# A change to a kernel

A Trainium2 kernel in raw Bass. Each change is traced through the code before it is run; then its result is given, and at the end why.

## The kernel

This version passes the check below. Parts that the changes do not touch are left out, as marked.

~~~python
from contextlib import ExitStack
from concourse import bass, mybir
F32 = mybir.dt.float32
F32R = mybir.dt.float32r
I8 = mybir.dt.int8
ALU = mybir.AluOpType
ACT = mybir.ActivationFunctionType
AX = mybir.AxisListType
P = 128
# ... lines 10 to 15 stand in the diff
G = 1024
FF = 2048
NT = B * T // P
DC = D // P
FC = FF // P
HALF = 512
EPS = 1e-5
SCALE = float(D) ** -0.5
# ... lines 24 to 32 left out
def perceiver_kernel(nc, x, ctx, wq, wk, wv, woT, bo, wgT, bg, freq, damp, phase, coup, woutT, bout, w1T, w2T, b2,
                     small, out):
    st = ExitStack()
    with st:
        def sb(name, shape, dt=F32):
            return st.enter_context(nc.sbuf_tensor(name, shape, dt))
        def sem(name):
            return st.enter_context(nc.semaphore(name))
        def region(*layouts):
            def words(layout):
                total = 0
                for _, shape, dt in layout:
                    n = 1 if dt != I8 else 0.25
                    for s in shape[1:]:
                        n *= s
                    total += n
                return total
            largest = max(layouts, key=words)
            made = []
            for layout in layouts:
                if layout is largest:
                    made.append(None)
                    continue
                with ExitStack() as short:
                    made.append([short.enter_context(nc.sbuf_tensor(*t)) for t in layout])
            made[layouts.index(largest)] = [sb(*t) for t in largest]
            return made
        def f(ap):
            return ap.bitcast(F32)
# ... lines 62 to 64 left out
        (w1t, w2t), (wvraw, woraw) = region(
            [("w1t", [P, DC, FF], I8), ("w2t", [P, FC, D], I8)],
            [("wvraw", [P, DC, D], F32), ("woraw", [P, DC, D], F32)])
# ... lines 68 to 74 left out
        ident = sb("ident", [P, P])
        ones = sb("ones", [P, 1])
# ... lines 77 to 85 left out
        b1c = sb("b1c", [P, FC])
        bqg = sb("bqg", [P, 2, DC])
# ... lines 88 to 93 left out
        rinv = sb("rinv", [P, NT])
        bqk = sb("bqk", [P, DC])
# ... lines 96 to 117 stand in the diff
            [("mt", [P, 4, S], F32), ("wk_hi", [P, DC, D], F32R)],
            [("wgq_hi", [P, DC, D], F32R)],
            [("wout_hi", [P, DC, D], F32R), ("wout_lo", [P, DC, D], F32R)])
        (wkraw, wqraw), (qT,), (wgg_hi, wgg_lo) = region(
            [("wkraw", [P, DC, D], F32), ("wqraw", [P, DC, D], F32)],
            [("qT", [P, DC, B * T], F32)],
            [("wgg_hi", [P, DC, D], F32R), ("wgg_lo", [P, DC, D], F32R)])
        ((wvo_hi, wvo_lo, s_t, work, prob, at, amsb, amt_hi, amt_lo),
# ... lines 126 to 132 stand in the diff
            [("k_raw", [P, NT, D], F32), ("v_raw", [P, NT, D], F32)],
            [("dep_hi", [P, NT, D], F32R), ("dep_lo", [P, NT, D], F32R),
             ("bkb", [P, D], F32), ("bvb", [P, D], F32), ("bias_o", [P, D], F32)],
            [("cvt_hi", [P, 2, D], F32R), ("cvt_lo", [P, 2, D], F32R), ("gate", [P, 2, D], F32),
# ... lines 137 to 150 stand in the diff
        consts, par_in, tpos_ok = sem("consts"), sem("par_in"), sem("tpos_ok")
        ln_stats, ln_var, ln_rstd, ln_ready, xn_turned, xt_hi_ok, xt_lo_ok = map(sem, (
            "ln_stats", "ln_var", "ln_rstd", "ln_ready", "xn_turned", "xt_hi_ok", "xt_lo_ok"))
        m1_ps, m1_hi_ok, m1_lo_ok, wvo_ps, wvo_hi_ok, wvo_lo_ok = map(sem, (
            "m1_ps", "m1_hi_ok", "m1_lo_ok", "wvo_ps", "wvo_hi_ok", "wvo_lo_ok"))
        sums_ok, sumq_ok, qbias_ps, qbias_ok, u_ps, ctok_sum, ctok_ok, xbias_ps, xbias_ok, xres_ok = map(sem, (
            "sums_ok", "sumq_ok", "qbias_ps", "qbias_ok", "u_ps", "ctok_sum", "ctok_ok", "xbias_ps", "xbias_ok",
# ... lines 158 to 168 stand in the diff
            "prob_turned", "at_ok", "am_ps", "am_ok", "amt_ps", "amt_hi_ok", "amt_lo_ok",
            "att_ps", "x1_ok"))
        wg_hi_ok, wg_lo_ok = ([sem(f"wg_{part}_ok{n}") for n in range(4)] for part in ("hi", "lo"))
        k_ps, v_ps, kb_ok, kact_ok, kfeat_ok, vb_ok, dep_ok, dep_hi_ok, dep_lo_ok = map(sem, (
            "k_ps", "v_ps", "kb_ok", "kact_ok", "kfeat_ok", "vb_ok", "dep_ok", "dep_hi_ok", "dep_lo_ok"))
        wq_ps, qact_ok, qf_ok, wg_ps, gate_ok, qg_ok = map(sem, (
            "wq_ps", "qact_ok", "qf_ok", "wg_ps", "gate_ok", "qg_ok"))
        conv_odd_ok = sem("conv_odd_ok")
        toe_zero, toe_in, lag_ok, conv_ps, conv_ok, conv_turned, cvt_hi_ok, cvt_lo_ok, mixed, wave_ok, \
            wave_hi_ok, wave_lo_ok = map(sem, (
                "toe_zero", "toe_in", "lag_ok", "conv_ps", "conv_ok", "conv_turned", "cvt_hi_ok", "cvt_lo_ok",
                "mixed", "wave_ok", "wave_hi_ok", "wave_lo_ok"))
        wout_hi_ok, wout_lo_ok, bout_ok, out_ps, x2_ok, b2_ok = map(sem, (
            "wout_hi_ok", "wout_lo_ok", "bout_ok", "out_ps", "x2_ok", "b2_ok"))
        w1s_ok, w2s_ok, up_ps, gelu_ok, g_hi_ok, g_lo_ok, down_used, last_down, final_ok = map(sem, (
# ... lines 184 to 186 left out
        def rows(w):
            return w.rearrange("(c p) n -> p c n", p=P)
        def dep_view(buf, h):
            return buf[:, :, :].rearrange("p n (c h e) -> p n c h e", c=DC, h=H)[:, :, :, h, :]
        def token(t):
            return slice(t * P, t * P + P)
# ... lines 193 to 195 left out
            return bank[(4, 5, 6, 7, 6, 7, 6, 7)[t]]
        def q_piece(n):
# ... lines 198 to 212 stand in the diff
            return xn[:, 1 if t == 7 else 0, :]
# ... lines 214 to 218 left out
            return xn6[:, t, :] if t < NT - 2 else xn[:, t - NT + 2, :]
# ... lines 220 to 231 stand in the diff
            def first_loads(o):
                sp.dma_start(wqraw[:, o, :], rows(wq)[:, o, :]).then_inc(wqk_in[o], 16)
                sp.dma_start(wkraw[:, o, :], rows(wk)[:, o, :]).then_inc(wqk_in[o], 16)
                if o == 0:
                    sp.dma_start(cols[:, :, :], small[0]).then_inc(small_in, 16)
# ... lines 237 to 240 left out
            def abs_load(k):
                if k >= 3:
# ... lines 243 to 280 stand in the diff
            sp.dma_start(bias_o[:, :], bout.partition_broadcast(P)).then_inc(bout_in, 16)
            for k in range(2 * DC):
                if k < 3:
                    sp.wait_ge(wg_lo_ok[k + 1], DC)
                else:
                    sp.wait_ge(tern_ok, k - 2)
# ... lines 287 to 289 left out
            for m, part in enumerate((toe_hi, toe_lo)):
                shifted = bass.AP(tensor=lags.tensor, offset=m * H * 2 * T, ap=[[1, T], [2 * T, H], [1, T]])
# ... lines 292 to 297 stand in the diff
            for t in range(NT):
# ... lines 299 to 302 left out
        def _(pool):
            steps = [0]
            def link(ins):
                steps[0] += 1
                ins.then_inc(pool_step, 1)
# ... lines 308 to 313 left out
            pool.memset(ones[:, :], 1.0).then_inc(consts, 1)
# ... lines 315 to 358 left out
            for n in range(2 * DC):
# ... lines 360 to 362 left out
                pool.tensor_tensor(qfT[:, c, tokens], qfT[:, c, tokens], gate[:, n % 2, :], ALU.mult).then_inc(qg_ok, 1)
# ... lines 364 to 384 left out
        def _(act):
# ... lines 386 to 389 left out
            def xt_part(n, t, src):
                act.wait_ge(xn_turned, n + 1)
                act.activation(xt_hi[:, :, token(t)], src[:, :].rearrange("p (c n) -> p c n", c=DC),
                               ACT.Copy).then_inc(xt_hi_ok, 1)
# ... lines 394 to 396 left out
            act.activation(cpl[0:H, :], cpl[0:H, :], ACT.Exp, bias=nmax[0:H, :], scale=1.0,
# ... lines 398 to 404 stand in the diff
            def first_tiles(ts):
# ... lines 406 to 410 left out
            def q_part(n):
                d, h = q_piece(n)
                act.wait_ge(q_ps, n + 1)
                act.activation(qT[:, d, half(h)], q_bank(n)[:, :], ACT.Identity, bias=qbias[:, d:d + 1],
                               scale=1.0).then_inc(q_ok, 1)
# ... lines 416 to 446 left out
            q_part(6)
# ... lines 448 to 459 stand in the diff
                    act.wait_ge(exp_ok, p)
# ... lines 461 to 463 left out
                act.activation(s_t[:, :], bank[2][:, :], ACT.Identity, bias=ctok[:, p:p + 1],
                               scale=1.0).then_inc(scores_ok, 1)
# ... lines 466 to 470 left out
            def at_part(p):
                act.wait_ge(prob_turned, p + 1)
                if p:
                    act.wait_ge(am_ps, p)
                act.activation(at[:, :, :, :], bank[4][:, :].rearrange("p (c b n) -> p b c n", c=SC, b=2),
                               ACT.Copy).then_inc(at_ok, 1)
            def am_part(p):
                act.wait_ge(am_ps, p + 1)
                if p:
                    act.wait_ge(amt_ps, p)
                act.activation(amsb[:, :], bank[5][:, :], ACT.Copy).then_inc(am_ok, 1)
            def amt_hi_part(p):
# ... lines 483 to 485 left out
                act.activation(amt_hi[:, :], bank[7][:, :], ACT.Copy).then_inc(amt_hi_ok, 1)
            def ln2_apply(t):
                if t == 7:
                    act.wait_ge(xres_ok, NT)
                elif t:
                    act.wait_ge(xn_turned, NT + t)
                ln_apply(NT + t, t, ln2_xn(t))
            for i in range(NT):
                if i == 1:
                    wvo_hi_part(2)
# ... lines 496 to 503 stand in the diff
                    xt_part(NT + i - 3, i - 3, ln2_bank(i - 3))
# ... lines 505 to 507 left out
                if i == 1:
# ... lines 509 to 518 stand in the diff
                    ln2_apply(i - 2)
# ... lines 520 to 525 left out
            split_hi(1, wv_hi, 0, DC // 2)
# ... lines 527 to 529 left out
            act.wait_ge(scored, DC * NT)
# ... lines 531 to 536 left out
            ln2_apply(7)
# ... lines 538 to 544 stand in the diff
                if t >= 2:
# ... lines 546 to 555 left out
                act.activation(dep_hi[:, t, :], xn[:, t % 2, :], ACT.Copy).then_inc(dep_hi_ok, 1)
            act.wait_ge(wg_lo_ok[2], DC)
            act.wait_ge(wg_lo_ok[3], DC)
# ... lines 559 to 564 stand in the diff
                if n < 2:
# ... lines 566 to 568 left out
                act.activation(xn[:, n % 2, :], bank[4 + n % 4][:, :], ACT.Exp, bias=bqg[:, 0, c:c + 1],
                               scale=1.0).then_inc(qact_ok, 1)
            act.wait_ge(tern_ok, 8)
            for h in range(0, H, 2):
                act.wait_ge(conv_ps, h + 1)
                act.activation(dep_view(conv, h), bank[h % 4][:, 0:256].rearrange("p (n c e) -> p n c e", n=NT, c=DC),
                               ACT.Copy).then_inc(conv_ok, 1)
# ... lines 576 to 580 left out
            for n in range(2 * DC + 1):
                if n < 2 * DC:
# ... lines 583 to 586 left out
                    act.activation(gate[:, n % 2, :], bank[6 + n % 2][:, :], ACT.Sigmoid, bias=bqg[:, 1, c:c + 1],
# ... lines 588 to 591 left out
                    act.activation(cvt_hi[:, n % 2, :], bank[n % 2][:, :], ACT.Copy).then_inc(cvt_hi_ok, 1)
# ... lines 593 to 598 stand in the diff
                    act.wait_ge(wq_ps, 2 * DC)
                    act.activation(wout_hi[:, :, :], woutraw[:, :, :], ACT.Copy).then_inc(wout_hi_ok, 1)
                if n == 2 * DC - 1:
                    act.wait_ge(rinv_ok, NT)
                    act.activation(rsum[:, :], ones[:, :], ACT.Gelu)
# ... lines 604 to 620 left out
        def _(dve):
            steps = [0]
            def link(ins):
                steps[0] += 1
                ins.then_inc(dve_step, 1)
# ... lines 626 to 636 left out
            def xt_lo_part(n, t, src):
                dve.wait_ge(xt_hi_ok, n + 1)
                dve.tensor_tensor(xt_lo[:, :, token(t)], src[:, :].rearrange("p (c n) -> p c n", c=DC),
# ... lines 640 to 647 stand in the diff
                    dve.wait_ge(x_in[t // 2], 16)
# ... lines 649 to 652 left out
            def row_sum(to, raw, col, o):
                scale = cols[:, col, o:o + 1]
                if o == 0:
                    return dve.tensor_scalar(to[:, :], raw[:, o, :], scale, None, ALU.mult)
                return dve.scalar_tensor_tensor(out=to[:, :], in0=raw[:, o, :], scalar=scale, in1=to[:, :],
                                                op0=ALU.mult, op1=ALU.add)
            def sumk_part(o):
# ... lines 660 to 665 stand in the diff
            dve.wait_ge(par_in, 64)
# ... lines 667 to 677 left out
            for o in range(DC):
                row_sum(sum_q, wqraw, 1, o).then_inc(sumq_ok, 1)
# ... lines 680 to 761 left out
            def wvo_lo_part(d):
                dve.wait_ge(wvo_hi_ok, d + 1)
                dve.tensor_tensor(wvo_lo[:, d, :], wvo_bank(d)[:, :], f(wvo_hi[:, d, :]),
                                  ALU.subtract).then_inc(wvo_lo_ok, 1)
            def scales():
                dve.wait_ge(abssum_ps, 1)
                spread = bank[5][0:H, T:2 * T]
                dve.tensor_copy(lag_hi[0:H, :], spread).then_inc(lag_ok, 1)
                dve.wait_ge(lag_ok, 1)
                dve.tensor_tensor(lag_lo[0:H, :], spread, f(lag_hi[0:H, :]), ALU.subtract).then_inc(lag_ok, 1)
                link(dve.tensor_reduce(winv[:, 0:2], bank[5][:, 0:2 * DC].rearrange("p (n k) -> p n k", n=2), AX.X,
                                       ALU.add))
                link(dve.tensor_scalar(winv[:, 0:2], winv[:, 0:2], 1.0 / (FF * D), 1e-8, ALU.mult, ALU.max))
                dve.reciprocal(winv[:, 2:4], winv[:, 0:2]).then_inc(scale_ok, 1)
# ... lines 776 to 787 stand in the diff
                dve.wait_ge(att_ps, p + 1)
                dve.wait_ge(rinv_ok, p + 1)
                dve.scalar_tensor_tensor(out=resid[:, p, :], in0=bank[6][:, :], scalar=rinv[:, p:p + 1],
                                         in1=resid[:, p, :], op0=ALU.mult, op1=ALU.add).then_inc(x1_ok, 1)
            def ln2_stats(t):
                dve.wait_ge(x1_ok, t + 1)
                layer_stats(NT + t, t)
            def top8(p, k):
                src = work if k else s_t
                if k:
                    dve.wait_ge(topk, 8 * p + 2 * k)
                else:
                    dve.wait_ge(scores_ok, p + 1)
                    if p:
                        dve.wait_ge(topk, 8 * p)
                dve.max(mx8[:, k, :], src[:, :]).then_inc(topk, 1)
                dve.wait_ge(topk, 8 * p + 2 * k + 1)
                if k == 0:
                    dve.tensor_scalar(nmax[:, :], mx8[:, 0, 0:1], -SCALE, None, ALU.mult).then_inc(nmax_ok, 1)
                dve.match_replace(work[:, :], mx8[:, k, :], src[:, :], GONE).then_inc(topk, 1)
            def kept_part(p):
                dve.wait_ge(exp_ok, p + 1)
                dve.wait_ge(topk, 8 * p + 8)
                dve.scalar_tensor_tensor(out=prob[:, :], in0=work[:, :], scalar=GONE, in1=prob[:, :],
                                         op0=ALU.is_equal, op1=ALU.mult, accum_out=rsum[:, :]).then_inc(kept_ok, 1)
            def rinv_part(p):
                dve.wait_ge(kept_ok, p + 1)
                dve.reciprocal(rinv[:, p:p + 1], rsum[:, :]).then_inc(rinv_ok, 1)
# ... lines 816 to 843 stand in the diff
                if i >= 2:
                    add_att(i - 2)
# ... lines 846 to 855 stand in the diff
            amt_lo_part(6)
            xt_lo_part(NT + 5, 5, ln2_bank(5))
            rinv_part(7)
            split_lo(1, wv_lo, wv_hi)
            dve.wait_ge(am_ps, NT)
            split_lo(2, wgq_lo, wgq_hi)
# ... lines 862 to 868 left out
            def deposit(t):
                dve.wait_ge(dep_hi_ok, t + 1)
                dve.tensor_tensor(dep_lo[:, t, :], xn[:, t % 2, :], f(dep_hi[:, t, :]),
                                  ALU.subtract).then_inc(dep_lo_ok, 1)
# ... lines 873 to 947 left out
            for n in range(2 * FC):
# ... lines 949 to 953 left out
                dve.tensor_tensor(g_lo[:, n % 2, :], g32[:, n % 2, :], f(g_hi[:, n % 2, :]),
                                  ALU.subtract).then_inc(g_lo_ok, 1)
# ... lines 956 to 966 left out
        def _(pe):
# ... lines 968 to 971 left out
            def turn(to, tile):
                for c in range(DC):
                    ins = pe.transpose(to[:, token(c)], tile[:, token(c)], ident[:, :])
                return ins
            def m1_step(o):
                pe.wait_ge(wqk_in[o], 32)
                for e in range(DC):
                    ins = pe.matmul(bank[e][:, :], wqraw[:, o, token(e)], wkraw[:, o, :], start=(o == 0),
                                    stop=(o == DC - 1))
                    if o == DC - 1:
                        ins.then_inc(m1_ps, 1)
# ... lines 983 to 989 left out
            pe.wait_ge(consts, 4)
# ... lines 991 to 1000 stand in the diff
                d, h = q_piece(n)
                if h:
                    pe.wait_ge(xt_lo_ok, NT)
                if n >= 4:
# ... lines 1005 to 1011 stand in the diff
            turn_first(4)
# ... lines 1013 to 1022 left out
            def coupling():
                pe.wait_ge(cpr_ok, 2)
                pe.wait_ge(xt_lo_ok, 7)
                pe.matmul(bank[6][:, 0:H], cpr[0:H, :], ident[0:H, 0:H], start=True, stop=True).then_inc(coup_ps, 1)
            def x_bias():
                pe.wait_ge(sums_ok, 2 * DC)
# ... lines 1029 to 1036 left out
            def totals():
                pe.wait_ge(abs_ok, 2 * DC)
                pe.wait_ge(wvo_lo_ok, 2)
# ... lines 1040 to 1043 left out
            def wvo_step(d, vs):
                if vs[0] == 0:
                    if d == 0:
                        pe.wait_ge(wo_in, 16)
                        pe.wait_ge(wv_in, 16)
                        pe.wait_ge(norm_ok, 1)
# ... lines 1050 to 1056 stand in the diff
                    ins = pe.matmul(wvo_bank(d)[:, :], wvraw[:, v, token(d)], woraw[:, v, :], start=(v == 0),
                                    stop=(v == DC - 1))
                if vs[-1] == DC - 1:
                    ins.then_inc(wvo_ps, 1)
# ... lines 1061 to 1068 left out
            def k_product(t, ds):
                if ds[0] == 0:
                    pe.wait_ge(xt_lo_ok, NT + t + 1)
                    if t == 1:
                        pe.wait_ge(scores_ok, NT)
                    if t >= 2:
                        pe.wait_ge(kb_ok, t - 1)
                for d in ds:
                    if t == 0:
                        pe.wait_ge(wg_lo_ok[0], d + 1)
                    ins = three(bank[2 * (t % 2)][:, :], xt_hi[:, d, token(t)], xt_lo[:, d, token(t)], wk_hi[:, d, :],
                                wk_lo[:, d, :], d == 0, d == DC - 1)
                if ds[-1] == DC - 1:
                    ins.then_inc(k_ps, 1)
            def v_product(t):
# ... lines 1084 to 1087 left out
                for d in range(DC):
                    if t == 0:
                        pe.wait_ge(wg_lo_ok[1], d + 1)
                    ins = three(bank[2 * (t % 2) + 1][:, :], xt_hi[:, d, token(t)], xt_lo[:, d, token(t)],
# ... lines 1092 to 1139 stand in the diff
                if pair == 0:
                    pe.wait_ge(lag_ok, 2)
                    pe.wait_ge(scale_ok, 1)
                else:
                    pe.wait_ge(am_ok, pair)
                for c in range(SC):
                    for par in range(2):
                        ins = pe.matmul(bank[5][par * T:par * T + T, :], at[:, par, c, :],
                                        ctx_tile(2 * pair + par)[:, c, :], start=(c == 0), stop=(c == SC - 1))
# ... lines 1149 to 1164 stand in the diff
                    ins = three(bank[6][:, :], amt_hi[:, token(d)], amt_lo[:, token(d)], wvo_hi[:, d, :],
                                wvo_lo[:, d, :], d == 0, d == DC - 1)
                ins.then_inc(att_ps, 1)
            def turn_prob(pair):
                pe.wait_ge(kept_ok, pair + 1)
                if pair:
                    pe.wait_ge(at_ok, pair)
                else:
                    pe.wait_ge(wvo_lo_ok, DC)
                if pair >= 2:
                    pe.wait_ge(xt_lo_ok, NT + min(pair - 1, 5))
                turn(bank[4], prob).then_inc(prob_turned, 1)
            def ln2_turn(t):
                pe.wait_ge(ln_ready, NT + t + 1)
# ... lines 1179 to 1185 stand in the diff
                    pe.wait_ge(am_ok, NT)
# ... lines 1187 to 1194 stand in the diff
                    ln2_turn(i - 3)
                score(i, 0)
                score(i, 1)
                if i >= 2:
                    project(i - 2)
                if i == 0:
                    wvo_step(0, whole)
# ... lines 1202 to 1209 stand in the diff
                score(i, 3)
                if i >= 1:
# ... lines 1212 to 1235 left out
            def features(to, hi, lo, n):
                c, tokens = piece(n)
                for d in range(DC):
                    ins = three(to, hi[:, d, token(c)], lo[:, d, token(c)], xt_hi[:, d, tokens], xt_lo[:, d, tokens],
# ... lines 1240 to 1248 left out
            for h in range(H):
                if h >= 4:
                    pe.wait_ge(conv_odd_ok if h % 2 else conv_ok, h // 2 - 1)
                to = bank[h % 4][:, 0:NT * HD].rearrange("p (n c e) -> p n c e", n=NT, c=DC)
                three(to, toe_hi[:, h, :], toe_lo[:, h, :], dep_view(dep_hi, h), dep_view(dep_lo, h), True,
                      True).then_inc(conv_ps, 1)
            def wave_out(t):
# ... lines 1256 to 1262 left out
                for c in range(DC):
                    ins = three(bank[4 + t % 2][:, :], wave_hi[:, c, token(t)], wave_lo[:, c, token(t)],
# ... lines 1265 to 1275 left out
            for n in range(2 * DC + 1):
                if n < 2 * DC:
# ... lines 1278 to 1286 left out
                    for k in range(4):
                        ins = pe.transpose(bank[n % 2][:, token(k)], conv[:, 4 * h + k, token(c)], ident[:, :])
# ... lines 1289 to 1302 left out
            def down(n):
# ... lines 1304 to 1309 left out
                for k in range(4):
# ... lines 1311 to 1313 left out
                    to = bank[down_bank(t)][:, :]
                    pe.matmul(to, g_lo[:, n % 2, token(k)], w2s[:, n % 2, :], start=(c == 0), stop=False)
                    ins = pe.matmul(to, g_hi[:, n % 2, token(k)], w2s[:, n % 2, :], start=False, stop=(c == FC - 1))
# ... lines 1317 to 1320 left out
            for n in range(2 * FC + 1):
                if n < 2 * FC:
# ... lines 1323 to 1326 left out
                    for d in range(DC):
                        pe.matmul(bank[n % 2][:, :], w1s[:, n % 2, d, :], xt_lo[:, d, half(n // FC)], start=(d == 0),
                                  stop=False)
                        ins = pe.matmul(bank[n % 2][:, :], w1s[:, n % 2, d, :], xt_hi[:, d, half(n // FC)],
# ... lines 1331 to 1336 left out
def kernel(x, ctx_1024, L0_xattn_Wq, L0_xattn_bq, L0_xattn_Wk, L0_xattn_bk, L0_xattn_Wv, L0_xattn_bv, L0_xattn_Wo,
# ... lines 1338 to 1365 left out
    ins = {}
    for name, v in arrays.items():
        arrays[name] = v = np.ascontiguousarray(v)
        ins[name] = nc.dram_tensor(name, v.shape, mybir.dt.from_np(v.dtype), kind="ExternalInput").ap()
    out = nc.dram_tensor("out", (B, T, D), F32, kind="ExternalOutput").ap()
    small = [ins.pop(n) for n in ("attn_bias_cols", "b1_cols", "wave_bias_cols")]
    perceiver_kernel(nc, small=small, out=out, **ins)
    r = run_bass_kernel_spmd(nc, [arrays], core_ids=[0])
    return r.results[0]["out"]
~~~

## The check

Each version is built for the chip and then run in the instruction-level simulator with its race detector on. The run must end, and the outputs must be finite and agree with the reference within bounds. A version can fail by a data race, a semaphore race, a deadlock, NaN or inf, wrong values, a read of memory that it has not written, or a refusal by the build. The simulator fills memory that was never written with NaN and refuses most reads of bytes that still belong to an earlier tile.

## Change 1, to the kernel above

~~~diff
--- before.py
+++ after.py
@@ -10,6 +10,7 @@
 B, T, D = 16, 64, 512
 S = 512
 SC = S // P
+BLK = 32
 H = 16
 HD = D // H
 E8 = 8
@@ -96,22 +97,23 @@
         bqk1 = sb("bqk1", [P, 1])
         wabs = sb("wabs", [P, 8])
         winv = sb("winv", [P, 4])
-        (ctxr,), (wgraw,), (wk_lo,), (qfT, conv), (wst,) = region(
+        (ctxr,), (wgraw,), (wk_lo, wgq_lo), (conv, qfT), (wst,) = region(
             [("ctxr", [P, 4, SC, D], F32)],
             [("wgraw", [P, 4, DC, D], F32)],
-            [("wk_lo", [P, DC, D], F32R)],
-            [("qfT", [P, DC, B * T], F32), ("conv", [P, NT, D], F32)],
+            [("wk_lo", [P, DC, D], F32R), ("wgq_lo", [P, DC, D], F32R)],
+            [("conv", [P, NT, D], F32), ("qfT", [P, DC, B * T], F32)],
             [("wst", [P, 4, FF], F32)])
         (ctx2,), \
             (xn6, targ, tdec, habs, cpr, wpar, wtmp, cpl, tpos), \
-            (wv_hi, wv_lo, wgq_lo), (toe_hi, toe_lo, _, woutraw), (wave_hi, wave_lo) = region(
+            (wgraw2, wv_hi, wv_lo), (wst2,), (_, woutraw, toe_hi, toe_lo), (wave_hi, wave_lo) = region(
             [("ctx2", [P, 4, SC, D], F32)],
             [("xn6", [P, NT - 2, D], F32), ("targ", [P, H, CT], F32), ("tdec", [P, H, CT], F32), ("habs", [P, H, NC], F32),
              ("cpr", [P, P], F32), ("wpar", [P, 3, H], F32), ("wtmp", [P, 6, H], F32), ("cpl", [P, H], F32),
              ("tpos", [P, CT], F32)],
-            [("wv_hi", [P, DC, D], F32R), ("wv_lo", [P, DC, D], F32R), ("wgq_lo", [P, DC, D], F32R)],
-            [("toe_hi", [P, H, P], F32R), ("toe_lo", [P, H, P], F32R), ("apart", [P, DC, D], F32),
-             ("woutraw", [P, DC, D], F32)],
+            [("wgraw2", [P, 2, DC, D], F32), ("wv_hi", [P, DC, D], F32R), ("wv_lo", [P, DC, D], F32R)],
+            [("wst2", [P, 2, FF], F32)],
+            [("apart", [P, DC, D], F32), ("woutraw", [P, DC, D], F32), ("toe_hi", [P, H, P], F32R),
+             ("toe_lo", [P, H, P], F32R)],
             [("wave_hi", [P, DC, B * T], F32R), ("wave_lo", [P, DC, B * T], F32R)])
         (m1_hi, m1_lo), (mt, wk_hi), (wgq_hi,), (wout_hi, wout_lo) = region(
             [("m1_hi", [P, DC, D], F32R), ("m1_lo", [P, DC, D], F32R)],
@@ -126,7 +128,7 @@
          (k_raw, v_raw),
          (dep_hi, dep_lo, bkb, bvb, bias_o),
          (cvt_hi, cvt_lo, gate, bias_2, w1s, w2s, g32, g_hi, g_lo),
-         (wab, turns, sum_k, sum_q, bias_x)) = region(
+         (wab, turns, sum_k, sum_q, bias_x, sum_p)) = region(
             [("wvo_hi", [P, DC, D], F32R), ("wvo_lo", [P, DC, D], F32R),
              ("s_t", [P, S], F32), ("work", [P, S], F32), ("prob", [P, S], F32), ("at", [P, 2, SC, T], F32),
              ("amsb", [P, D], F32), ("amt_hi", [P, D], F32R), ("amt_lo", [P, D], F32R)],
@@ -137,14 +139,15 @@
              ("bias_2", [P, D], F32), ("w1s", [P, 2, DC, P], F32R), ("w2s", [P, 2, D], F32R),
              ("g32", [P, 2, D], F32), ("g_hi", [P, 2, D], F32R), ("g_lo", [P, 2, D], F32R)],
             [("wab", [P, 3, FF], F32), ("turns", [P, H, CT], F32), ("sum_k", [P, D], F32), ("sum_q", [P, D], F32),
-             ("bias_x", [P, D], F32)])
+             ("bias_x", [P, D], F32), ("sum_p", [P, D // 2], F32)])
         bank = [st.enter_context(nc.psum_tensor(f"bank{n}", [P, 512], F32)) for n in range(8)]
         small_in, bo_in, wo_in, wv_in = map(sem, ("small_in", "bo_in", "wo_in", "wv_in"))
         wst_in = [sem(f"wst_in{n}") for n in range(3)]
         wab_in = [sem(f"wab_in{n}") for n in range(3)]
         wqk_in = [sem(f"wqk_in{n}") for n in range(DC)]
         x_in = [sem(f"x_in{n}") for n in range(4)]
-        ctx_in = [sem(f"ctx_in{n}") for n in range(8)]
+        ctx_in = [sem(f"ctx_in{n}") for n in range(6)]
+        raw_in = [sem(f"raw_in{n}") for n in range(2)]
         kvb_in, wout_in, bout_in, b2_in, stored = map(sem, ("kvb_in", "wout_in", "bout_in", "b2_in", "stored"))
         wg_in = [sem(f"wg_in{n}") for n in range(4)]
         pool_step, dve_step = sem("pool_step"), sem("dve_step")
@@ -158,11 +161,11 @@
             "xres_ok"))
         abs_ok, abssum_ps, scale_ok, scaled_ok, tern_ok = map(sem, (
             "abs_ok", "abssum_ps", "scale_ok", "scaled_ok", "tern_ok"))
-        q_ps, q_ok = sem("q_ps"), sem("q_ok")
+        q_ps, q_ok, sump_ok = sem("q_ps"), sem("q_ok"), sem("sump_ok")
         sp_u, lag_put, arg_ok, cos_ok, dec_ok, kern_ok, norm_ps, norm_ok = map(sem, (
             "sp_u", "lag_put", "arg_ok", "cos_ok", "dec_ok", "kern_ok", "norm_ps", "norm_ok"))
         cmax_ok, cexp_ok, cpr_ok, coup_ps, mix_ok = map(sem, ("cmax_ok", "cexp_ok", "cpr_ok", "coup_ps", "mix_ok"))
-        ctx_turned, mt_ok, mt1_ok, scored, scores_ok = map(sem, ("ctx_turned", "mt_ok", "mt1_ok", "scored", "scores_ok"))
+        ctx_turned, mt_ok, block_ok, scored, scores_ok = map(sem, ("ctx_turned", "mt_ok", "block_ok", "scored", "scores_ok"))
         topk, nmax_ok, exp_ok, kept_ok, rinv_ok = map(sem, (
             "topk", "nmax_ok", "exp_ok", "kept_ok", "rinv_ok"))
         prob_turned, at_ok, am_ps, am_ok, amt_ps, amt_hi_ok, amt_lo_ok, att_ps, x1_ok = map(sem, (
@@ -198,15 +201,24 @@
             return n % DC, n // DC
         def q_bank(n):
             return bank[n % 4]
+        def ctx_home(b):
+            return (2, 3, 5, 6, 0, 1)[b % 6]
         def ctx_tile(b):
-            return (ctxr if b % 8 < 4 else ctx2)[:, b % 4, :, :]
+            n = ctx_home(b)
+            return (ctx2 if n < 4 else ctxr)[:, n % 4, :, :]
+        def raw_pair(i):
+            return ctxr[:, 3 * (i % 2), :, :].rearrange("p c d -> p (c d)").rearrange("p (m e) -> p m e", e=2 * BLK)
+        def blocks_first(row):
+            return row.rearrange("p (g q i) -> p q g i", q=2, i=BLK)
+        def in_blocks(row):
+            return row.rearrange("p (q g i) -> p q g i", q=2, i=BLK)
         def w_chunk(k):
             q = k % 4
             return rows(w1T)[:, q, :] if k < 4 else rows(w2T)[:, 4 * q:4 * q + 4, :]
         def w_place(k, at):
             return at if k < 4 else at.rearrange("p (c n) -> p c n", c=4)
-        def w_slot(n):
-            return n
+        def wg_tile(n):
+            return wgraw2[:, n - 1, :, :] if n in (1, 2) else wgraw[:, n, :, :]
         def ln2_bank(t):
             return bank[(4, 4, 4, 4, 4, 3, 4, 5)[t]]
         def ln2_xn(t):
@@ -220,12 +232,10 @@
         lags = nc.dram_tensor("lags", (2, H, 2 * T), F32, kind="Internal").ap()
         def wvo_bank(d):
             return bank[(4, 5, 6, 4)[d]]
-        def ctx_bank(j):
-            return bank[(0, 1, 3, 6, 0, 1, 3, 7)[j]]
-        def copied(i, j):
-            return 7 * i + max(j, 1)
-        def wst_slot(k):
-            return 1 + k % 3
+        def ctx_bank(n):
+            return bank[(0, 1, 3)[n % 3]]
+        def wst_tile(k):
+            return wst2[:, k % 3, :] if k % 3 < 2 else wst[:, 3, :]
         block = st.enter_context(nc.Block())
         @block.sync
         def _(sp):
@@ -243,38 +253,56 @@
                     sp.wait_ge(abs_ok, k - 2)
                 sp.dma_start(w_place(k, wab[:, k % 3, :]), w_chunk(k)).then_inc(wab_in[k % 3], 16)
             def ternary_load(k):
-                sp.dma_start(w_place(k, wst[:, wst_slot(k), :]), w_chunk(k)).then_inc(wst_in[k % 3], 16)
+                sp.dma_start(w_place(k, wst_tile(k)), w_chunk(k)).then_inc(wst_in[k % 3], 16)
             for o in range(DC):
                 first_loads(o)
             for k in range(3):
                 abs_load(k)
             sp.dma_start(woraw[:, :, :], rows(woT)).then_inc(wo_in, 16)
             sp.dma_start(bias_x[:, :], bo.partition_broadcast(P)).then_inc(bo_in, 16)
-            for b in range(B):
-                if b == 4:
+            def raw_load(i):
+                both = ctx[2 * i:2 * i + 2].rearrange("b (m j) e -> j (b m) e", j=BLK)
+                for g in range(4):
+                    sp.dma_start(raw_pair(i)[BLK * g:BLK * g + BLK, :, :],
+                                 both[:, :, 2 * BLK * g:2 * BLK * g + 2 * BLK]).then_inc(raw_in[i % 2], 16)
+            def ctx_load(b):
+                sp.dma_start(ctx_tile(b), rows(ctx[b])).then_inc(ctx_in[b % 6], 16)
+            raw_load(0)
+            ctx_load(0)
+            for k in range(3, 2 * DC):
+                if k == 2 * DC - 2:
+                    sp.dma_start(wvraw[:, :, :], rows(wv)).then_inc(wv_in, 16)
+                abs_load(k)
+            raw_load(1)
+            for b in range(1, 4):
+                ctx_load(b)
+            sp.dma_start(b1c[:, :], small[1]).then_inc(small_in, 16)
+            sp.dma_start(bqg[:, :, :], small[2]).then_inc(small_in, 16)
+            for i in range(2, NT):
+                sp.wait_ge(block_ok, DC * (i - 1))
+                raw_load(i)
+                if i == 2:
                     sp.wait_ge(ctok_ok, 1)
                     sp.wait_ge(mix_ok, 1)
                     sp.wait_ge(norm_ok, 1)
-                if b >= 8:
-                    sp.wait_ge(am_ps, b // 2 - 3)
-                sp.dma_start(ctx_tile(b), rows(ctx[b])).then_inc(ctx_in[b % 8], 16)
-                if b == 1:
-                    for k in range(3, 2 * DC):
-                        if k == 2 * DC - 2:
-                            sp.dma_start(wvraw[:, :, :], rows(wv)).then_inc(wv_in, 16)
-                        abs_load(k)
-                if b == 3:
-                    sp.dma_start(b1c[:, :], small[1]).then_inc(small_in, 16)
-                    sp.dma_start(bqg[:, :, :], small[2]).then_inc(small_in, 16)
-                if b == 4:
+                else:
+                    sp.wait_ge(am_ps, i - 2)
+                ctx_load(2 * i)
+                ctx_load(2 * i + 1)
+                if i == 3:
                     sp.wait_ge(lag_ok, 2)
                     sp.wait_ge(tpos_ok, 5)
                     for m, part in enumerate((lag_hi, lag_lo)):
                         sp.dma_start(lags[m, :, T:2 * T], lag_none[0:H, :]).then_inc(lag_put, 16)
                         sp.dma_start(lags[m, :, 0:T], f(part[0:H, :])).then_inc(lag_put, 16)
             for n in range(4):
-                sp.wait_ge(am_ps, 5 + n // 2)
-                sp.dma_start(wgraw[:, w_slot(n), :, :], rows(wgT[n])).then_inc(wg_in[n], 16)
+                if n == 0:
+                    sp.wait_ge(block_ok, DC * (NT - 1))
+                elif n == 1:
+                    sp.wait_ge(am_ps, NT - 2)
+                elif n == 3:
+                    sp.wait_ge(block_ok, DC * NT)
+                sp.dma_start(wg_tile(n), rows(wgT[n])).then_inc(wg_in[n], 16)
             sp.wait_ge(abs_ok, 2 * DC)
             sp.dma_start(bkb[:, :], bg[0].partition_broadcast(P)).then_inc(kvb_in, 16)
             sp.dma_start(bvb[:, :], bg[1].partition_broadcast(P)).then_inc(kvb_in, 16)
@@ -292,6 +320,7 @@
                 for q in range(2):
                     sp.dma_start(f(part[q * T:q * T + T, :, (1 - q) * T:(1 - q) * T + T]),
                                  shifted).then_inc(toe_in, 16)
+            sp.wait_ge(tern_ok, 2 * DC)
             sp.dma_start(woutraw[:, :, :], rows(woutT)).then_inc(wout_in, 16)
             sp.wait_ge(conv_ps, H)
             sp.dma_start(bias_2[:, :], b2.partition_broadcast(P)).then_inc(b2_in, 16)
@@ -398,7 +427,9 @@
                            accum_out=rsum[0:H, :]).then_inc(cexp_ok, 1)
             def m1_hi_part(e):
                 act.wait_ge(m1_ps, e + 1)
-                act.activation(m1_hi[:, e, :], bank[e][:, :], ACT.Copy).then_inc(m1_hi_ok, 1)
+                act.activation(in_blocks(m1_hi[:, e, 0:D // 2]), blocks_first(bank[e][:, 0:D // 2]),
+                               ACT.Copy).then_inc(m1_hi_ok, 1)
+                act.activation(m1_hi[:, e, D // 2:D], bank[e][:, D // 2:D], ACT.Copy).then_inc(m1_hi_ok, 1)
             def wvo_hi_part(d):
                 act.wait_ge(wvo_ps, d + 1)
                 act.activation(wvo_hi[:, d, :], wvo_bank(d)[:, :], ACT.Copy).then_inc(wvo_hi_ok, 1)
@@ -448,12 +479,12 @@
             q_part(7)
             def split_hi(n, hi, a, b):
                 act.wait_ge(wg_in[n], 16)
-                act.activation(hi[:, a:b, :], wgraw[:, w_slot(n), a:b, :], ACT.Copy).then_inc(wg_hi_ok[n], b - a)
+                act.activation(hi[:, a:b, :], wg_tile(n)[:, a:b, :], ACT.Copy).then_inc(wg_hi_ok[n], b - a)
             def mt_part(i, j):
-                act.wait_ge(ctx_turned, 2 * DC * i + j + 1)
-                if i or j >= 4:
-                    act.wait_ge(scored, DC * i - 1 + j // 2)
-                act.activation(mt[:, j % 4, :], ctx_bank(j)[:, :], ACT.Copy).then_inc(mt_ok, 1)
+                act.wait_ge(ctx_turned, DC * i + j + 1)
+                if i or j >= 2:
+                    act.wait_ge(scored, DC * i + 2 * (j // 2) - 1)
+                act.activation(mt[:, j % 2, :], ctx_bank(DC * i + j)[:, :], ACT.Copy).then_inc(mt_ok, 1)
             def scores_part(p):
                 act.wait_ge(scored, DC * (p + 1))
                 if p:
@@ -496,8 +527,7 @@
                 if i >= 2:
                     am_part(i - 2)
                 mt_part(i, 0)
-                mt_part(i, 2)
-                mt_part(i, 3)
+                mt_part(i, 1)
                 if i >= 2:
                     amt_hi_part(i - 2)
                 if i >= 3:
@@ -509,10 +539,8 @@
                     wvo_hi_part(3)
                 if i == NT - 1:
                     split_hi(0, wk_hi, 0, DC)
-                mt_part(i, 4)
-                mt_part(i, 5)
-                mt_part(i, 6)
-                mt_part(i, 7)
+                mt_part(i, 2)
+                mt_part(i, 3)
                 if i >= 1:
                     at_part(i - 1)
                 if i >= 2:
@@ -538,7 +566,7 @@
             def scale_part(k):
                 act.wait_ge(scale_ok, 1)
                 act.wait_ge(wst_in[k % 3], 16 * (k // 3 + 1))
-                v = wst[:, wst_slot(k), :]
+                v = wst_tile(k)
                 act.activation(v, v, ACT.Copy, scale=winv[:, 2 + k // 4:3 + k // 4]).then_inc(scaled_ok, 1)
             for t in range(NT):
                 act.wait_ge(kb_ok, t + 1)
@@ -559,6 +587,8 @@
             act.wait_ge(small_in, 48)
             for n in range(2 * DC):
                 c, tokens = piece(n)
+                if n == 2:
+                    act.wait_ge(tern_ok, 6)
                 act.wait_ge(wq_ps, n + 1)
                 act.activation(qfT[:, c, tokens], bank[4 + n % 4][:, :], ACT.Relu, bias=bqg[:, 0, c:c + 1],
                                scale=1.0).then_inc(qact_ok, 1)
@@ -593,6 +623,8 @@
                 if n:
                     c, tokens = piece(n - 1)
                     act.wait_ge(wave_ok, n)
+                    if n == 3:
+                        act.wait_ge(wout_lo_ok, 1)
                     act.activation(wave_hi[:, c, tokens], qfT[:, c, tokens], ACT.Copy).then_inc(wave_hi_ok, 1)
                 if n == 0:
                     act.wait_ge(wout_in, 16)
@@ -640,8 +672,10 @@
                                   f(xt_hi[:, :, token(t)]), ALU.subtract).then_inc(xt_lo_ok, 1)
             d, u, z, z2, q, a = (wtmp[:, n, :] for n in range(6))
             def m1_lo_part(e):
-                dve.wait_ge(m1_hi_ok, e + 1)
-                dve.tensor_tensor(m1_lo[:, e, :], bank[e][:, :], f(m1_hi[:, e, :]),
+                dve.wait_ge(m1_hi_ok, 2 * e + 2)
+                dve.tensor_tensor(in_blocks(m1_lo[:, e, 0:D // 2]), blocks_first(bank[e][:, 0:D // 2]),
+                                  in_blocks(f(m1_hi[:, e, 0:D // 2])), ALU.subtract).then_inc(m1_lo_ok, 1)
+                dve.tensor_tensor(m1_lo[:, e, D // 2:D], bank[e][:, D // 2:D], f(m1_hi[:, e, D // 2:D]),
                                   ALU.subtract).then_inc(m1_lo_ok, 1)
             def first_stats(ts):
                 for t in ts:
@@ -660,6 +694,8 @@
                 dve.wait_ge(wqk_in[o], 32)
                 row_sum(sum_k, wkraw, 0, o).then_inc(sums_ok, 1)
                 dve.wait_ge(sums_ok, o + 1)
+                if o == DC - 1:
+                    dve.tensor_copy(in_blocks(sum_p[:, :]), blocks_first(sum_k[:, 0:D // 2])).then_inc(sump_ok, 1)
             dve.wait_ge(small_in, 16)
             link(dve.tensor_tensor(bqk[:, :], cols[:, 0, :], cols[:, 1, :], ALU.mult))
             link(dve.tensor_reduce(bqk1[:, :], bqk[:, :], AX.X, ALU.add))
@@ -776,12 +812,12 @@
             def ternary(k):
                 dve.wait_ge(scaled_ok, k + 1)
                 to = (w1t if k < 4 else w2t)[:, :, :].rearrange("p c n -> p (c n)")
-                dve.tensor_scalar(to[:, k % 4 * FF:k % 4 * FF + FF], wst[:, wst_slot(k), :], 1.0, -1.0, ALU.min,
+                dve.tensor_scalar(to[:, k % 4 * FF:k % 4 * FF + FF], wst_tile(k), 1.0, -1.0, ALU.min,
                                   ALU.max).then_inc(tern_ok, 1)
             def split_lo(n, lo, hi, a=0, b=DC):
                 for c in range(a, b):
                     dve.wait_ge(wg_hi_ok[n], c + 1)
-                    dve.tensor_tensor(lo[:, c, :], wgraw[:, w_slot(n), c, :], f(hi[:, c, :]),
+                    dve.tensor_tensor(lo[:, c, :], wg_tile(n)[:, c, :], f(hi[:, c, :]),
                                       ALU.subtract).then_inc(wg_lo_ok[n], 1)
             def add_att(p):
                 dve.wait_ge(xres_ok, p + 1)
@@ -816,28 +852,34 @@
             def amt_lo_part(p):
                 dve.wait_ge(amt_hi_ok, p + 1)
                 dve.tensor_tensor(amt_lo[:, :], bank[7][:, :], f(amt_hi[:, :]), ALU.subtract).then_inc(amt_lo_ok, 1)
-            def mt1_part(i):
-                dve.wait_ge(ctx_turned, 2 * DC * i + 2)
-                if i:
-                    dve.wait_ge(scored, DC * i - 1)
-                dve.tensor_copy(mt[:, 1, :], ctx_bank(1)[:, :]).then_inc(mt1_ok, 1)
+            def block_part(i, q):
+                if q == 0:
+                    dve.wait_ge(raw_in[i % 2], 64 * (i // 2 + 1))
+                if i or q:
+                    dve.wait_ge(scored, DC * i + 2 * q)
+                for par in range(2):
+                    dve.transpose(out=mt[:, 2 + par, :].rearrange("p (m i) -> p m i", i=BLK),
+                                  in_=raw_pair(i)[:, 16 * par:16 * par + 16, BLK * q:BLK * q + BLK]).then_inc(block_ok, 1)
             for i in range(NT):
+                block_part(i, 0)
+                if i == 0:
+                    wvo_lo_part(0)
+                    block_part(0, 1)
+                    wvo_lo_part(1)
+                    continue
+                top8(i - 1, 0)
+                top8(i - 1, 1)
                 if i == 1:
                     wvo_lo_part(2)
-                if i >= 1:
-                    top8(i - 1, 2)
-                mt1_part(i)
-                if i == 0:
-                    wvo_lo_part(0)
+                top8(i - 1, 2)
+                top8(i - 1, 3)
                 if i >= 2:
                     amt_lo_part(i - 2)
-                if i >= 1:
-                    top8(i - 1, 3)
-                    kept_part(i - 1)
+                kept_part(i - 1)
+                rinv_part(i - 1)
+                block_part(i, 1)
                 if i >= 3:
                     xt_lo_part(NT + i - 3, i - 3, ln2_bank(i - 3))
-                if i >= 1:
-                    rinv_part(i - 1)
                 if i == 1:
                     wvo_lo_part(3)
                     scales()
@@ -846,10 +888,8 @@
                     ln2_stats(i - 2)
                 if i == NT - 1:
                     split_lo(0, wk_lo, wk_hi)
-                top8(i, 0)
-                top8(i, 1)
-                if i == 0:
-                    wvo_lo_part(1)
+            top8(7, 0)
+            top8(7, 1)
             top8(7, 2)
             top8(7, 3)
             kept_part(7)
@@ -991,10 +1031,11 @@
             for t in range(4):
                 turn_first(t)
             m1_step(DC - 1)
-            pe.wait_ge(sums_ok, DC)
+            pe.wait_ge(sump_ok, 1)
             pe.wait_ge(xt_lo_ok, 1)
             for e in range(DC):
-                pe.matmul(bank[4][:, e:e + 1], sum_k[:, token(e)], ones[:, :], start=True, stop=True)
+                pe.matmul(bank[4][:, e:e + 1], (sum_p if e < 2 else sum_k)[:, token(e)], ones[:, :], start=True,
+                          stop=True)
             pe.matmul(bank[4][:, DC:DC + 1], bqk1[:, :].to_broadcast([P, P]), ones[:, :], start=True,
                       stop=True).then_inc(qbias_ps, 1)
             def q_product(n):
@@ -1005,7 +1046,7 @@
                     pe.wait_ge(q_ok, n - 3)
                 for e in range(DC):
                     if n == 0:
-                        pe.wait_ge(m1_lo_ok, e + 1)
+                        pe.wait_ge(m1_lo_ok, 2 * e + 2)
                     ins = three(q_bank(n)[:, :], m1_hi[:, e, token(d)], m1_lo[:, e, token(d)], xt_hi[:, e, half(h)],
                                 xt_lo[:, e, half(h)], e == 0, e == DC - 1)
                 ins.then_inc(q_ps, 1)
@@ -1050,7 +1091,7 @@
                     elif d == 1:
                         pe.wait_ge(ctok_sum, NT)
                     elif d == 2:
-                        pe.wait_ge(mt_ok, copied(0, 3))
+                        pe.wait_ge(mix_ok, 1)
                     else:
                         pe.wait_ge(wvo_lo_ok, 1)
                 for v in vs:
@@ -1092,48 +1133,31 @@
                                 wv_hi[:, d, :], wv_lo[:, d, :], d == 0, d == DC - 1)
                 ins.then_inc(v_ps, 1)
             def chunk(i, j):
-                b, d = 2 * i + j % 2, j // 2
-                if d == 0:
-                    pe.wait_ge(ctx_in[b % 8], 16 * (b // 8 + 1))
-                if j == 3:
-                    if i == 0:
-                        pe.wait_ge(mix_ok, 1)
-                    elif i == 1:
-                        pe.wait_ge(wvo_lo_ok, 3)
-                    elif i == 2:
-                        pe.wait_ge(mt_ok, copied(1, 3))
-                    else:
-                        pe.wait_ge(x1_ok, i - 2)
-                elif j == 7:
-                    if i == 0:
-                        pe.wait_ge(xbias_ok, 1)
-                    elif i == 1:
-                        pe.wait_ge(mt_ok, copied(0, 7))
-                    else:
-                        pe.wait_ge(amt_lo_ok, i - 1)
-                elif j == 5:
-                    pe.wait_ge(mt1_ok, i + 1)
-                elif j >= 4:
-                    pe.wait_ge(mt_ok, copied(i, j - 4))
-                elif i:
-                    pe.wait_ge(mt_ok, copied(i - 1, j + 4))
+                n, b, d = DC * i + j, 2 * i + j % 2, 2 + j // 2
+                if j < 2:
+                    pe.wait_ge(ctx_in[b % 6], 16 * (b // 6 + 1))
+                if n >= 3:
+                    pe.wait_ge(mt_ok, n - 2)
                 else:
-                    pe.wait_ge(q_ok, (5, 6, 8)[j])
+                    pe.wait_ge(q_ok, (5, 6, 8)[n])
                 for c in range(SC):
-                    ins = pe.transpose(ctx_bank(j)[:, token(c)], ctx_tile(b)[:, c, token(d)], ident[:, :])
+                    ins = pe.transpose(ctx_bank(n)[:, token(c)], ctx_tile(b)[:, c, token(d)], ident[:, :])
                 ins.then_inc(ctx_turned, 1)
-            def score(pair, d):
-                pe.wait_ge(mt_ok, copied(pair, 2 * d + (d > 0)))
-                if d == 0:
-                    pe.wait_ge(mt1_ok, pair + 1)
+            def score(pair, s):
+                if s % 2:
+                    pe.wait_ge(block_ok, DC * pair + s + 1)
+                else:
+                    pe.wait_ge(mt_ok, DC * pair + s + 2)
+                if s == 0:
                     if pair:
                         pe.wait_ge(scores_ok, pair)
                     else:
                         pe.wait_ge(q_ok, 2 * DC)
+                d = (2, 0, 3, 1)[s]
                 for par in range(2):
                     b = 2 * pair + par
                     ins = pe.matmul(bank[2][par * T:par * T + T, :], qT[:, d, b * T:b * T + T],
-                                    mt[:, (2 * d + par) % 4, :], start=(d == 0), stop=(d == DC - 1))
+                                    mt[:, 2 * (s % 2) + par, :], start=(s == 0), stop=(s == DC - 1))
                 ins.then_inc(scored, 1)
             def weigh(pair):
                 pe.wait_ge(at_ok, pair + 1)
@@ -1149,16 +1173,15 @@
                 ins.then_inc(am_ps, 1)
             def join(pair):
                 pe.wait_ge(am_ok, pair + 1)
-                pe.wait_ge(mt_ok, copied(min(pair + 1, NT - 1), 7))
-                if pair == NT - 1:
+                if pair:
                     pe.wait_ge(amt_lo_ok, pair)
+                else:
+                    pe.wait_ge(xbias_ok, 1)
                 turn(bank[7], amsb).then_inc(amt_ps, 1)
             def project(pair):
                 pe.wait_ge(amt_lo_ok, pair + 1)
                 if pair == 0:
                     pe.wait_ge(wvo_lo_ok, DC)
-                if pair < NT - 2:
-                    pe.wait_ge(mt_ok, copied(pair + 2, 3))
                 else:
                     pe.wait_ge(x1_ok, pair)
                 for d in range(DC):
@@ -1179,7 +1202,7 @@
                 if t < 5:
                     pe.wait_ge(at_ok, t + 2)
                 elif t == 5:
-                    pe.wait_ge(mt_ok, copied(NT - 1, 7))
+                    pe.wait_ge(mt_ok, DC * NT)
                 elif t == 6:
                     pe.wait_ge(at_ok, NT)
                 else:
@@ -1187,8 +1210,8 @@
                 turn(ln2_bank(t), ln2_xn(t)).then_inc(xn_turned, 1)
             whole = tuple(range(DC))
             for i in range(NT):
-                for j in range(4):
-                    chunk(i, j)
+                chunk(i, 0)
+                chunk(i, 1)
                 if i >= 2:
                     join(i - 2)
                 if i >= 3:
@@ -1202,8 +1225,8 @@
                 if i == 1:
                     wvo_step(3, whole)
                     totals()
-                for j in range(4, 8):
-                    chunk(i, j)
+                chunk(i, 2)
+                chunk(i, 3)
                 if i >= 1:
                     turn_prob(i - 1)
                 score(i, 2)
~~~

### Trace

1. Hunks in order.
- BLK = 32 is added.
- Regions: `wk_lo` gains `wgq_lo`; `conv`/`qfT` swap places; `wgraw2`, `wst2` join the ctx2 region; `apart`/`woutraw` go ahead of `toe_hi`/`toe_lo`; `sum_p` is new.
- Semaphores: `ctx_in` has 6, `raw_in` 2; `block_ok` replaces `mt1_ok`; `sump_ok` is new.
- Helpers: `ctx_home`, `ctx_tile`, `raw_pair`, `blocks_first`, `in_blocks`, `wg_tile`, `ctx_bank` (banks 0, 1, 3), `wst_tile`.
- SP: raw loads, ctx loads, `wg_in` loads, a `tern_ok` wait before `woutraw`.
- ACT: `m1_hi` in two halves, `mt_part` for four chunks, waits at n==2 and n==3.
- DVE: `m1_lo` in two halves, `sum_p`, `block_part` in place of `mt1_part`, new loop order.
- PE: `sum_p` in the bias, `m1_lo_ok` at 2e+2, `chunk`, `score`, `join`, `project`, `ln2_turn`.

2. Layout of the block transpose. `raw_load(i)` views ctx[2i:2i+2] as `j (b m) e`, with s = 32m+j and 16 values of m per batch. Group g puts columns 64g..64g+63 on partitions 32g..32g+31. Each piece is [32, 32, 64], and `raw_pair` is [P, 32, 64] from SC*D = 2048 floats, which fits. `block_part(i, q)` transposes [128, 16, 32] into `mt[:, 2+par, :]` as [128, 16, 32]. By the Trainium skill's VectorE page the DVE transposes 32x32 blocks independently. Partition 32g+j, block m, column e' goes to partition 32g+e', free 32m+j = s. So mt row 32g+e' holds column 64g+32q+e'. For q=0 the contraction rows are columns 64g+e', for q=1 64g+32+e'.

3. Does m1 follow that order? `blocks_first(row)` splits 256 columns as (g q i) to q g i; `in_blocks` stores (q g i). Position q*128+g*32+i holds column 64g+32q+i, which agrees with step 2. `qT[:, d]` for d=0,1 is formed from `m1_hi[:, e, token(d)]`, with rows in that permuted order. `score` has d=(2,0,3,1): s=1 reads d=0 with mt slots 2,3 filled at q=0; s=3 reads d=1 after q=1. The columns agree. The bias from `sum_k` (d = column) becomes `sum_p` for e<2, permuted alike. `x_bias` and `ctok` are unseen; where they use qT or m1 they need the order, and that cannot be settled on the printed lines. `u_ps` likely contracts with bqk or sum_q, unaffected by output column order in ctok, which is a sum over x features.

4. `sum_p` timing. The last `sumk_part(3)` waits `sums_ok` >= 4 and copies sum_k[:, 0:256], with `sump_ok` 1. PE waits `sump_ok` >= 1, then reads sum_p and sum_k. The copy is after the sum on a completed wait, so both are covered. `x_bias` waits sums_ok 2*DC, unaltered. For operand shape, `in_blocks(sum_p)` of 256 columns is [P, 2, 4, 32], four dims, and the source [P, 2, 4, 32] has the same. Four dims including the partition are within the 4-D layout.

5. `m1_hi_ok` counts two per e. `m1_lo_part(e)` waits 2e+2; ACT runs in order, and PE waits `m1_lo_ok` 2e+2. Does some unseen line wait on m1_hi_ok or m1_lo_ok by the old count? A lower-count wait there would be weaker, but none is printed. Bank[e] reuse by q_product goes through m1_lo_ok: n=0 writes bank 0 after lo 2, and at e=3 needs 8, so banks 1 to 3 are clear when n=1 starts.

6. raw_pair slots are ctxr[0] and ctxr[3]; ctx_home uses ctx2[2], ctx2[3], ctxr[1], ctxr[2], ctx2[0], ctx2[1]. `ctx_home(b)` 5 and 6 are n>=4, so ctxr[1], ctxr[2]. Loads for b=0..3 go to ctx2[2], ctx2[3], ctxr[1], ctxr[2]. Early loads of ctx2[2:4] now come before `mix_ok` and `norm_ok`. That region also holds xn6 (6*512=3072 words), targ, tdec, habs and others, while ctx2[2] begins at word 4*2048=8192 − 2*2048 = 4096. Is word 4096 onward used? xn6 takes 3072 words, then targ is H*CT, tdec H*CT, habs H*NC. CT and NC are in lines left out. If CT is 64, targ covers words 3072..4096 and tdec 4096..5120, overlapping ctx2[2]. For no overlap everything after xn6 must be below 1024 words: 2*16*CT + 16*NC + 128 + 48 + 96 + 16 + CT. For CT=16: 512+16*NC+288+16 = 816+16*NC, so NC up to 13 fits. The tile `turns` [P, H, CT] and `kern` spread T=64 lags suggest CT = T/NC or similar; the lags of T=64 columns for H=16 as [P,...] are a reduced form. The bound turns on hidden constants.

7. Is that load gated otherwise? `raw_load(0)`, `ctx_load(0)` follow woraw with no wait besides; ctx2[2] is written early. In the old code b=4 to 7 went to ctx2 after ctok_ok, mix_ok, norm_ok. The author kept those waits for i == 2, whose b=4,5 go to ctx2[0], ctx2[1], words 0..4095, precisely the short-lived tiles. The choice of slots 2 and 3 for the early loads fits tiles ending at or below word 4096. The pairing of the waits with b=4,5 supports the reading but proves nothing.

8. ctx reuse. b=6 goes to ctx2[2] at i=3, after `am_ps` >= 1 (pair 0 weighed, ctx 0 and 1). b=6,7 replace b=0,1: correct. i=4: b=8,9 replace 2,3 after am_ps 2. The last, i=7, replaces b=8,9 after am_ps 5, pair 4 done. Chunk transposes of those tiles precede weigh in PE order. ctx_in[b%6] value 16*(b//6+1): b=15 on sem 3, third load, 48. Correct, one load at a time per semaphore.

9. raw reuse. i=2 waits block_ok >= 4, pair 0's four transposes. raw_in[i%2] counts 4*16=64 per pair; wait 64*(i//2+1). Load i+2 starts only after pair i is consumed, so increments do not mix.

10. SP order for deadlock. raw_load(2) needs block_ok 4, which needs scored 2 at q=1 of pair 0 on DVE. For k=3..7 abs_load needs abs_ok, unchanged in kind. block_part(0,0) on DVE needs raw_in; then wvo_lo_part(0) needs wvo_step(0), run on PE in i==0 after score(0,1). score(0,0) needs mt_ok 2 from mt_part 0,1; score(0,1) needs block_ok 2. block_part(0,1) needs scored 2. wvo_step(1) waits as before; step 2's wait on mix_ok is already met early. The wvraw slot and PE are unaffected. wvo_step 2 needs bank 6, previously tied to mt copied(0,3).

11. wvo_lo_part(1) now stands before block_part(1,0). Does PE issue wvo_step(1) before it needs DVE's pair 1? Old placement of wvo_lo_part(1) was at the end of i=0, after top8(0,0..1); PE issues step 1 around the end of i=0, and DVE's q=1 was done by then, so score(0,3) (block_ok 4) is met. PE's step 1 waits ctok_sum NT, from engines earlier. No cycle on the printed lines.

12. mt slots. ACT writes mt 0,1: chunk j waits scored DC*i + 2(j//2) − 1: i=0, j=2: 1 (s=0 read slots 0,1). i=1, j=0: scored 3 (s=2). Correct. DVE slots 2,3: q=1 waits 4i+2, q=0 waits 4i (s=3 done). score waits mt_ok 4p+s+2: s=0 → 4p+2, s=2 → 4p+4; block_ok: s=1 → 2, s=3 → 4. Correct. The prefetch by PE: chunk n waits mt_ok n−2, bank reuse n−3 in banks 0, 1, 3. All right.

13. Bank conflicts. Bank 3 for n%3==2: ln2_bank(5) is bank 3; `ln2_turn(5)` waits mt_ok 32, fine. k_product t=1 uses bank 2 after scores_ok 8, and v_product uses bank 1 and 3; t=0 bank 0 follows chunk 30 (bank 0), whose copy mt_ok 31 is awaited by score(7,2) on mt_ok 32. Bank 3's last chunk is 29. xt_lo of t=5 before v_product t=1 is in left-out lines but bound by xt_lo_ok in v_product. Bank 6: wvo d=2 waits mix_ok; wvo d=2 against coup_ps, previously via chunk 3. Bank 7: join(0) waits xbias_ok, pair p waits amt_lo_ok p, the previous read of bank 7.

14. `project(pair)`: `if pair == 0: wvo_lo_ok DC; else: x1_ok pair`. The diff removes the `if pair < NT - 2` and its wait line, leaving `else` bound to `if pair == 0`. Project p waits x1_ok p, meaning pair p−1's bank 6 was read. Pair 0: wvo_lo_ok 4 covers d=2's read of bank 6. Is x1_ok reachable? add_att(i-2) on DVE sits after rinv in trip i, PE's project(i-2) in trip i after score(i,1). For i=3, project(1) needs x1_ok 1 from add_att(0) in DVE trip 2, after block_part(2,1). Met.

15. DVE trip i≥2 against PE: block_part(i,0) needs scored 4i; top8(i-1) needs scores_ok i; amt_lo_part(i-2) needs join(i-2), which PE issues after chunk(i,1); chunks 4i, 4i+1 need mt_ok 4i−1, from ACT mt_part(i−1,2) and before; met. kept_part needs ACT exp of i−1. block_part(i,1) needs scored 4i+2: score(i,0), score(i,1). PE between: join (am_ok i−1, amt_lo i−2), ln2_turn(i−3) waits at_ok i−1. ACT at_part(i−2) ran in trip i−1. PE's turn_prob(i−1) needs kept_ok i, before it chunk(i,2), chunk(i,3) needing mt_ok 4i, 4i+1. ACT mt_part(i,2) waits scored 4i+1. Clear.

16. xt_lo_part(NT+i−3) on DVE comes after block_part(i,1); turn_prob(i−1) waits xt_lo_ok NT+min(i−2,5), i.e. t=i−3 by trip i, before score(i,2). DVE needs only scored 4i+2 first. ACT xt_part(i−3) follows ln2_turn(i−3). Clear.

17. wg tiles. ctxr slots 0 and 3 are wgraw 0, 3; wgraw2 is words 0..4095 of the ctx2 region, i.e. ctx2[0], ctx2[1]. n=0 → ctxr[0], raw pair 6, waits block_ok 28. n=1,2 → ctx2[0,1], holding b=10,11 (pair 5, am_ps 6). n=3 → ctxr[3], pair 7, block_ok 32. Correct. wv_hi/wv_lo lie at ctx2[2..3], b=12,13 (pair 6): split_hi(1) on ACT is after trip 7; whether am_ps 7 is awaited before it is at unseen lines 520 to 525, yet ACT am_part(6) waits am_ps 7, and the order with it is unseen. wgq_lo now shares ctxr[1..?]: wk_lo at words 0..2047 (ctxr[0], wgraw[0]), wgq_lo at ctxr[1], b=14 (pair 7: b%6=2, n=5, ctxr[1]); split_lo(2) follows `am_ps NT`. wk_lo overlies wgraw[0] in place, elementwise as before.

18. `wst_tile`: wst2 slots 0,1 overlie ctx2[0,1] = wgraw2 (n=1,2); wst[:,3] overlies wgraw[3]. SP waits wg_lo_ok[k+1]: k=0 → n=1, k=1 → n=2, k=2 → n=3. Correct. conv (words 0..4095 of ctxr) and qfT (4096..8191): qfT's upper half meets wst[3] at 6144..8191, c=2 on. Act at n==2 waits tern_ok 6 before c... k=2 and k=5 use wst 3; tern_ok 6 covers k=5. piece(2) depends on an unseen line. conv at 0..4095 overlies wk_lo, wgq_lo: read before wq_ps. qfT at 4096 is ctxr[2], free.

19. toe_hi at words 4096..., apart/woutraw at 0..4095; woutraw 2048..4095 is wst2[1], guarded by tern_ok 8. toe overlays wv_hi/wv_lo; the earlier toe guard is unseen. wave_hi (0..4095) overlies woutraw, hence `wout_lo_ok` at n==3; wave_hi c tokens from piece(n−1): c=2 onward at 2048, so n−1=2 may be c=1 or c=2... wout split reads woutraw at n==0. If piece(n)=(n//2, n%2), n=5 starts c=2; with n=3 safely earlier. wave_lo (4096..8191) overlies toe, after conv.

20. Forecast. The plain orderings hold. The riskiest new access is the early ctx_load(0) into ctx2[2] against the tiles beside xn6, whose sizes CT and NC are unprinted; the slot choice closes it only by design. Next are the unseen waits on m1 counts. A pass is likelier than not; otherwise a race would be first.

Verdict before the run: it passes the check (chance of passing: 70 in 100).

### Result

The version failed with a data race.

~~~text
RaceCondition: Single-core race (core 0)
WRITE(mt) without proper synchronization with prior op READ(m1_hi) which is PE instruction #150, but this WRITE is only synchronized with PE instructions through #141.
Prior Instruction I-2529 :  PE Matmult out=[dt.float32@bank3_set:[[512, 128], [1, 512]]] in=[dt.float32r@xt_hi_set+2560:[[4096, 128], [1, 512]], dt.float32r@m1_hi_set+1408:[[2048, 128], [1, 128]]] start_tensor_calc=False stop_tensor_calc=False tile_size=(128, 128) tile_position=(0, 0) 
Current Instruction I-1464 : DVE StreamTranspose wait:S[raw_in0]>=64 out=[dt.float32@mt_set+1024:[[2048, 128], [1, 512]]] in=[dt.float32@ctxr_set:[[8192, 128], [64, 16], [1, 32]]]  update:S[block_ok]++1
~~~

## Why change 1 failed

Another version passed the same check. Against the failing version:

~~~diff
--- before.py
+++ after.py
@@ -857,6 +857,8 @@
                     dve.wait_ge(raw_in[i % 2], 64 * (i // 2 + 1))
                 if i or q:
                     dve.wait_ge(scored, DC * i + 2 * q)
+                else:
+                    dve.wait_ge(q_ps, 2 * DC)
                 for par in range(2):
                     dve.transpose(out=mt[:, 2 + par, :].rearrange("p (m i) -> p m i", i=BLK),
                                   in_=raw_pair(i)[:, 16 * par:16 * par + 16, BLK * q:BLK * q + BLK]).then_inc(block_ok, 1)
@@ -865,11 +867,11 @@
                 if i == 0:
                     wvo_lo_part(0)
                     block_part(0, 1)
-                    wvo_lo_part(1)
                     continue
                 top8(i - 1, 0)
                 top8(i - 1, 1)
                 if i == 1:
+                    wvo_lo_part(1)
                     wvo_lo_part(2)
                 top8(i - 1, 2)
                 top8(i - 1, 3)
~~~

The region line printed beside the change lays `("mt", [P, 4, S], F32)` over `("m1_hi", [P, DC, D], F32R)`: both are 2048 words, so mt slots 2 and 3 are `m1_hi` for e=2 and e=3. `block_part(0, 0)` writes `mt[:, 2 + par, :]`, but `if i or q:` skips the `scored` wait on that first call, leaving only `raw_in[0]` >= 64, which counts DMA completions. Nothing tells DVE that PE has finished the q products.

The message names the pair. The write starts at `mt_set+1024`. The read at `m1_hi_set+1408` is 2*512+384, so e=2, d=3; `xt_hi_set+2560` is e=2, second half. With bank3 that is q_product(7), the last. DVE was ordered only through PE #141, and the read is #150.

The repair adds `dve.wait_ge(q_ps, 2 * DC)` on exactly that branch. `ins.then_inc(q_ps, 1)` sits on the last matmul of each of the eight products, and the Trainium skill's TensorE page states that matmuls complete in program order, so at 8 every read of `m1_hi` by the q products is over. This cures the fault. The repair also moves `wvo_lo_part(1)` back behind `top8(0, 0)` and `top8(0, 1)`, as before the change; in both versions it comes after the write in the message, so it has no part in this race.

A chip would be exposed too: the engines run independently, per the skill's overview, and early raw data would let DVE overwrite weights still to be read (not run).

The trace in hindsight. Step 10 stopped short: "block_part(0,0) on DVE needs raw_in" recorded the sole wait, correctly, but used it only for deadlock. Step 12 then checked mt slots 2 and 3 from "q=0 waits 4i", though at i=0 `if i or q:` makes that wait absent, and closed with "Correct". Both steps assumed the slots were free at first use; neither asked what the bytes held before.

The region line with `m1_hi, m1_lo` and `mt, wk_hi`, together with the q_product hunk reading `m1_hi[:, e, token(d)]`, showed it. The removed `mt1_part` began with `dve.wait_ge(ctx_turned, 2 * DC * i + 2)`, a wait on PE chunks that likely follow the q products on its queue; the trace listed the replacement but not that lost wait. ACT's `mt_part` kept its `ctx_turned` wait.

Step 11's "No cycle" was not shown: the calls of `wvo_step(1, ...)` on PE and `wvo_hi_part(1)` on ACT are in lines left out, and the repair moved that very `wvo_lo_part(1)`.

Step 20's "The plain orderings hold" was false, and it ranked the early `ctx_load(0)` as riskiest. Step 6 left it open; the later version passes with that load untouched by its repair. Step 3's guess about `u_ps` rests on nothing printed.

To carry over. When a change feeds a buffer from a new producer and drops the old writer's wait, take the first trip with its conditionals evaluated, and check that the remaining waits order it after every reader of the other layout sharing those bytes.
